# A change to a kernel

A Trainium2 kernel in Tile. Each change is traced through the code before it is run; then its result is given, and at the end why.

## The inputs

From the reference program:

~~~python
kernel_name = 'mk_conv_attn_hybrid_d2_conv_nchw256_7828d5'
~~~

The reference program's inputs, by name, type and shape:

~~~text
x: float32 [8, 256, 32, 32]
L0_conv_w_qkv: float32 [256, 1536]
L0_conv_b_qkv: float32 [1536]
L0_conv_w_out: float32 [512, 256]
L0_conv_b_out: float32 [256]
L1_attn_W: float32 [256, 256]
L1_ffn_router_w: float32 [8, 256]
L1_ffn_w1: float32 [8, 256, 256]
L1_ffn_b1: float32 [8, 256]
L1_ffn_w2: float32 [8, 256, 256]
L1_ffn_b2: float32 [8, 256]
~~~

## The kernel

This version passes the check below. Parts that the changes do not touch are left out, as marked.

~~~python
from contextlib import ExitStack, nullcontext
import concourse.bass as bass
import concourse.tile as tile
from concourse import mybir
from concourse.bass import ts
from concourse.masks import make_identity
from concourse._compat import with_exitstack
from concourse.ap import dram_disjoint_views
F32 = mybir.dt.float32
I32 = mybir.dt.int32
AF = mybir.ActivationFunctionType
ALU = mybir.AluOpType
# ... lines 13 to 30 left out
):
    nc = tc.nc
    P = 128
    B, C, S = x.shape
    E, D, FF = w1.shape
    INNER = w_out.shape[0]
    DK = 64
    SCALE = DK ** (-0.5)
    NCC = C // P
    NT = S // P
    NH2 = S // 512
    NPAIR = INNER // P
    NFC = FF // P
    GROUPS = [list(range(B - 1))]
    R = 2
    BR = R * P
    WROW = NCC * FF + NFC * D + NFC + D
    NWB = 3
    NXB = NWB + 1
    dram = ctx.enter_context(tc.tile_pool(name="dram", bufs=1, space=bass.MemoryType.DRAM))
    const = ctx.enter_context(tc.tile_pool(name="const", bufs=1))
    one = ctx.enter_context(tc.tile_pool(name="one", bufs=1))
    two = ctx.enter_context(tc.tile_pool(name="two", bufs=2))
    four = ctx.enter_context(tc.tile_pool(name="four", bufs=4))
    expp = ctx.enter_context(tc.tile_pool(name="expp", bufs=6))
    small = ctx.enter_context(tc.tile_pool(name="small", bufs=6))
    rowp = ctx.enter_context(tc.tile_pool(name="rowp", bufs=3))
    keep = ctx.enter_context(tc.tile_pool(name="keep", bufs=8))
    ps_big = ctx.enter_context(tc.tile_pool(name="ps_big", bufs=3, space=bass.MemoryType.PSUM))
    ps_acc = ctx.enter_context(tc.tile_pool(name="ps_acc", bufs=2, space=bass.MemoryType.PSUM))
    def big(name):
        return ps_big.tile([P, 1024], F32, tag="big", name=name)
    def acc(name):
        return ps_acc.tile([P, 512], F32, tag="acc", name=name)
# ... lines 65 to 67 left out
    for _ in range(3):
# ... lines 69 to 73 left out
    wqkv = const.tile([P, NCC, 3, INNER], F32, name="wqkv")
    w_raw = one.tile([P, NCC, 3 * INNER], F32, tag="res", name="w_raw")
    next_x = two.tile([P, NCC, S], F32, tag="xT", name="xT_0")
    for cc in range(NCC):
        nc.sync.dma_start(next_x[:, cc, :], x[0, ts(cc, P), :])
        nc.sync.dma_start(w_raw[:, cc, :], w_qkv[ts(cc, P), :])
    for t in (2, 0, 1):
        for cc in range(NCC):
            copy = nc.scalar.copy if cc == 0 else nc.vector.tensor_copy
# ... lines 83 to 87 left out
    b_rows = two.tile([NPAIR, 2, P], F32, tag="xb", name="b_rows")
# ... lines 89 to 101 left out
    W_rows = two.tile([P, NCC, D], F32, tag="tr", name="W_rows")
# ... lines 103 to 107 left out
    ident = const.tile([P, P], F32, name="ident")
    make_identity(nc, ident)
    rank = const.tile([P, NT, E], F32, name="rank")
    for e in range(E):
        nc.gpsimd.memset(rank[:, :, e : e + 1], float(E - e))
# ... lines 113 to 116 left out
    NBMAX = max(2 * len(g) * S // BR + E - 1 for g in GROUPS)
# ... lines 118 to 131 left out
    before = const.tile([P, P], F32, name="before")
    nc.gpsimd.affine_select(
# ... lines 134 to 139 left out
        fill=0.0,
# ... lines 141 to 145 left out
    wbs = [const.tile([P, WROW], F32, name=f"wb_{i}") for i in range(NWB)]
    ps = acc("ps_bqk")
    for t in range(2):
        nc.tensor.transpose(ps[:, ts(t, NPAIR)], b_rows[:, t, :], ident[:NPAIR, :NPAIR])
# ... lines 150 to 154 left out
    ps = acc("ps_W")
    for ec in range(NCC):
        for dc in range(NCC):
            nc.tensor.transpose(
                ps[:, dc * D + ec * P : dc * D + (ec + 1) * P], W_rows[:, ec, ts(dc, P)], ident
            )
    WT = const.tile([P, NCC, D], F32, name="WT")
    nc.vector.tensor_copy(WT.rearrange("p dc e -> p (dc e)"), ps)
    ps = acc("ps_r")
    for dc in range(NCC):
        nc.tensor.transpose(ps[:, ts(dc, E)], r_rows[:, ts(dc, P)], ident[:E, :E])
    NG, GC = 4, P // 4
    rT = const.tile([P, NCC, GC], F32, name="rT")
    nc.vector.memset(rT, 0.0)
    nc.vector.tensor_copy(rT[:, :, :E], ps[:, : NCC * E].rearrange("p (dc e) -> p dc e", e=E))
    ps = acc("ps_b1")
    nc.tensor.transpose(ps[:, : E * NFC], b1_rows, ident[: E * NFC, : E * NFC])
    b1T = const.tile([P, E * NFC], F32, name="b1T")
    nc.vector.tensor_copy(b1T, ps[:, : E * NFC])
    NB = NT // NH2
    SQ = 32
    NQ = P // SQ
# ... lines 177 to 183 stand in the diff
            self.mv = small.tile([P, NT, 2], F32, tag="mv", name=f"mv_{name}")
            self.rstd = small.tile([P, NT], F32, tag="rstd", name=f"rstd_{name}")
        def blocks(self, first, end):
            t, mv, rstd = self.t, self.mv, self.rstd
            for i in range(first, end):
                st = small.tile(
                    [P, nc.vector.BN_STATS_DIM], F32, tag="st", name=f"st_{self.name}_{i}"
                )
                nc.vector.bn_stats(st, t[:, i, :])
                nc.vector.bn_aggr(mv[:, i, :], st)
            some = rstd[:, first:end]
            nc.vector.tensor_scalar_add(some, mv[:, first:end, 1], self.eps)
            nc.scalar.activation(some, some, AF.Sqrt)
            nc.vector.reciprocal(some, some)
            for i in range(first, end):
                written = nc.vector.tensor_scalar(
                    self.dst[:, i, :],
                    t[:, i, :],
                    mv[:, i, 0:1],
                    rstd[:, i : i + 1],
                    ALU.subtract,
                    ALU.mult,
                )
            return written
    def layer_norm(t, dst, eps, name):
        return Norm(t, dst, eps, name).blocks(0, NT)
    def to_channels(t, dst, name):
        for cc in range(NCC):
            pt = big(f"pt_{name}_{cc}")
            for i in range(NT):
                nc.tensor.transpose(pt[:, ts(i, P)], t[:, i, ts(cc, P)], ident)
            copied = nc.vector.tensor_copy(dst[:, cc, :], pt)
        return copied
    def prepare():
        zero = wbs[0][:, : 2 * D]
        with tc.issue_after(evicted[0, 0, 1].ins):
            nc.vector.memset(zero, 0.0)
        def fill(group):
            per = E * group.cap // (2 * P)
            return [
                nc.sync.dma_start(
                    group.rows.rearrange("(p c r) d -> p c (r d)", p=P, r=2)[:, c : c + 32],
                    zero.unsqueeze(1).to_broadcast([P, 32, 2 * D]),
                )
                for c in range(0, per, 32)
            ]
        first = fill(groups[0])[0]
        with tc.issue_after(first.ins):
            pack()
    def pack():
        wp = wpack.rearrange("(e p) c -> e p c", p=P)
        for dc in range(NCC):
            nc.sync.dma_start(
                wp[:, :, ts(dc, FF)], w1.rearrange("e (dc p) f -> dc e p f", p=P)[dc]
            )
        at = NCC * FF
        for fc in range(NFC):
            nc.sync.dma_start(
                wp[:, :, at + fc * D : at + (fc + 1) * D],
                w2.rearrange("e (fc p) d -> fc e p d", p=P)[fc],
            )
        at += NFC * D
        nc.sync.dma_start(
            wpack.rearrange("(e p) c -> p e c", p=P)[:, :, at : at + NFC],
            b1T.rearrange("p (e fc) -> p e fc", fc=NFC),
        )
        at += NFC
# ... lines 251 to 262 left out
    def project(b, xT, g, t, scalar=False):
        pq = big(f"pqk_{b}_{g}_{t}")
        dst = two.tile([P, S], F32, tag=f"qk{t}", name=f"qk{t}_{b}_{g}")
# ... lines 266 to 278 left out
    def project_pair(b, xT, g):
        pq = big(f"pqk_{b}_{g}")
        dsts, left = [], []
        for t in range(2):
            dst = two.tile([P, S], F32, tag=f"qk{t}", name=f"qk{t}_{b}_{g}")
# ... lines 284 to 298 left out
    class Begin:
        def __init__(self, b, xT):
            self.b, self.xT = b, xT
            self.v = None
            self.qks = [[]]
            self.todo = list(range(NT))
# ... lines 305 to 340 left out
    def nothing(*_):
        pass
    def load_squares(b):
        xs = one.tile([P, C // SQ, NH2, P], F32, tag="xa", name=f"xs_{b}")
# ... lines 345 to 349 left out
    def residual(b, xs):
        t1 = one.tile([P, NT, C], F32, tag="t1", name=f"t1_{b}")
# ... lines 352 to 358 left out
    def layer0(b, xT, begun, routing, xs):
        v, qks = begun.v, begun.qks
        array = None
        res = one.tile([P, NPAIR, S], F32, tag="res", name=f"res_{b}")
        steps = [(g, j) for g in range(NPAIR) for j in range(NT)]
        LAG = 2
        PROJECT = [(0, 3), *((g, 1) for g in range(1, NPAIR - 1))]
        seconds, turned = {}, {}
# ... lines 367 to 419 left out
        def divide(at):
            g, j = steps[at]
            rs = small.tile([P, 2], F32, tag="rs", name=f"rs_{b}_{g}_{j}")
# ... lines 423 to 431 left out
        def gather_values(at, turn):
# ... lines 433 to 437 left out
            for half in range(2):
                keys = ts(half, DK)
                n = (half + turn) % 2
                for h in range(2):
# ... lines 442 to 448 left out
                    if h == 0 and (j > 0 or turn > 0):
                        tc.add_manual_dep(mm.ins, past[1 - half].ins.name, BEHIND)
                turned[half] = relay.nop()
                tc.add_manual_dep(turned[half].ins, mm.ins.name, BEHIND)
# ... lines 453 to 457 left out
            if j == NT - 1:
                copied = [nc.scalar.copy(res[:, g, ts(n, 512)], po[n]) for n in range(NH2)]
            return mm
        last = len(steps) - 1
        def share(behind=None):
            try:
                return routing.send(behind)
            except StopIteration:
                return None
        for at in range(last + LAG + 1):
            g, j = steps[min(at, last)]
            early = at > LAG and j == 1 and (g, j) not in PROJECT
            if at <= last:
                with tc.issue_after(counted.ins) if counted else nullcontext():
                    score(at, 0, 0)
            if 0 < at <= last + 1:
                with tc.issue_after(counted.ins) if counted else nullcontext():
# ... lines 475 to 477 left out
            if at >= LAG:
                with tc.issue_after(counted.ins) if counted else nullcontext():
                    gather_values(at - LAG, 0)
                counted = None
            if at <= last:
                with tc.issue_after(seconds[1].ins) if 1 in seconds else nullcontext():
# ... lines 484 to 489 left out
                with tc.issue_after(seconds[0].ins):
                    ahead = divide(at - 1) if at > 0 else seconds[0]
                with tc.issue_after(ahead.ins):
                    first_max(at, 1)
            elif at == last + 1:
                divide(last)
# ... lines 496 to 500 left out
            if early:
                with tc.issue_after(copied[0].ins), tc.issue_after(copied[1].ins):
                    soften(at, 0)
            if at <= last and (g, j) in PROJECT:
                with tc.issue_after(firsts[at, 1].ins), tc.issue_after(array.ins):
# ... lines 506 to 508 left out
                if (g, j) == PROJECT[-1]:
                    with tc.issue_after(firsts[at, 1].ins):
                        t1 = residual(b, xs)
                if g == 0:
                    with tc.issue_after(mm.ins), tc.issue_after(firsts[at, 1].ins):
                        counted = share(pq)
                if b == B - 1 and (g, j) == PROJECT[-1]:
                    with tc.issue_after(firsts[at, 1].ins):
                        plan(groups[0])
            elif at <= last and (g, j) > PROJECT[1]:
                share(firsts[at, 1])
        for _ in routing:
            pass
        for i in range(NT):
            pr = acc(f"pr_{b}_{i}")
            for g in range(NPAIR):
                nc.tensor.matmul(
                    pr[:, :C], own(res[:, g, :], i), wo[:, g, :], start=(g == 0), stop=(g == NPAIR - 1)
# ... lines 527 to 533 stand in the diff
        nT = one.tile([P, NCC, S], F32, tag="nT", name=f"nT_{b}")
        to_channels(n1, nT, f"n1_{b}")
        fill("normed 1")
        xa = one.tile([P, NCC, S], F32, tag="xa", name=f"xa_{b}")
        for ec in range(NCC):
            px = big(f"px_{b}_{ec}")
            for dc in range(NCC):
                for n in range(NH2):
                    nc.tensor.matmul(
                        px[:, ts(n, 512)],
                        WT[:, dc, ts(ec, P)],
                        nT[:, dc, ts(n, 512)],
                        start=(dc == 0),
                        stop=(dc == NCC - 1),
                    )
            tick(("xa", ec), nc.vector.tensor_copy(xa[:, ec, :], px))
        t2 = t1
        def scores(i):
            psc = big(f"ps1_{b}_{i}")
            for ec in range(NCC):
                for n in range(NH2):
                    nc.tensor.matmul(
                        psc[:, ts(n, 512)],
                        xa[:, ec, ts(i, P)],
                        nT[:, ec, ts(n, 512)],
                        start=(ec == 0),
                        stop=(ec == NCC - 1),
                    )
            nmax = small.tile([P, 1], F32, tag="nmax", name=f"nmax_{b}_{i}")
            tick(("max", i), nc.vector.tensor_reduce(nmax, psc, AX.X, ALU.max, negate=True))
            ex = expp.tile([P, 1024], F32, tag="exps", name=f"ex1_{b}_{i}")
            ssum = small.tile([P, 1], F32, tag="ssum", name=f"ssum_{b}_{i}")
            nc.scalar.activation(ex, psc, AF.Exp, bias=nmax, scale=1.0, accum_out=ssum)
            return ex, ssum
        def turn(i, ex):
            sq = expp.tile([P, S], F32, tag="exps", name=f"sq_{b}_{i}")
            nc.vector.transpose(sq, ex)
            aT = expp.tile([P, S], F32, tag="exps", name=f"aT_{b}_{i}")
            to = aT.rearrange("p (m a q) -> p a m q", a=NQ, q=SQ)
            since = sq.rearrange("p (m k q) -> p k m q", k=NQ, q=SQ)
            for a in range(NQ):
                for k in range(NQ):
                    move = nc.sync.dma_start if (a + k) % 2 else nc.scalar.copy
                    move(to[ts(k, SQ), a], since[ts(a, SQ), k])
            return [aT[:, ts(m, P)] for m in range(NT)]
        def turn_now(i, ex):
            pt = big(f"pa_{b}_{i}")
            for m in range(NT):
                nc.tensor.transpose(pt[:, ts(m, P)], ex[:, ts(m, P)], ident)
            aT = two.tile([P, S], F32, tag="tr", name=f"aT_{b}_{i}")
# ... lines 584 to 590 stand in the diff
                    py[:, :D], aT[m], n1[:, m, :], start=(m == 0), stop=(m == NT - 1)
# ... lines 592 to 605 stand in the diff
            if i == 2:
                first, ex, ssum = pending.pop(0)
                mix(first, turn_now(first, ex), ssum)
            elif i > 2:
                mix(*pending.pop(0))
        fill("last weights")
        (last, ex, ssum) = pending.pop()
        ex = turn_now(last, ex)
        mix(*pending.pop())
        mix(last, ex, ssum)
# ... lines 616 to 622 stand in the diff
                    pl[ts(g, GC), :n],
                    rT[:, dc, :],
                    nT[:, dc, ts(g, n)],
                    start=(dc == 0),
                    stop=(dc == NCC - 1),
                )
        lT = two.tile([P, n], F32, tag="hb", name=f"lT_{b}")
# ... lines 630 to 640 stand in the diff
        l = tmp("g_l")
        nc.vector.tensor_copy(
            l.rearrange("p (g j) e -> p j g e", g=NG),
            pt[:, :n].rearrange("p (j g e) -> p j g e", g=NG, e=GC)[:, :, :, :E],
        )
        m = col("g_m")
        nc.vector.tensor_reduce(m, l, AX.X, ALU.max)
        p = tmp("g_p")
        nc.vector.tensor_sub(p, l, bcast(m, E))
        nc.scalar.activation(p, p, AF.Exp)
        yield
        z = col("g_z")
        nc.vector.tensor_reduce(z, p, AX.X, ALU.add)
        nc.vector.reciprocal(z, z)
        nc.vector.tensor_mul(p, p, bcast(z, E))
        def first_of_max(src, tag):
            top, best = col(f"{tag}_top"), col(f"{tag}_best")
# ... lines 658 to 664 stand in the diff
        top1, hot1 = first_of_max(p, "g_1")
        rest = tmp("g_rest")
        nc.vector.scalar_tensor_tensor(rest, hot1, -2.0, p, ALU.mult, ALU.add)
        top2, hot2 = first_of_max(rest, "g_2")
        total = col("g_total")
# ... lines 670 to 676 stand in the diff
    class Group:
        def __init__(self, n, items):
            self.n, self.items = n, items
            self.cap = len(items) * S
            self.nb = 2 * self.cap // BR + E - 1
            self.rows = dram.tile([E * self.cap, D], F32, name=f"rows_{n}")
            self.views = dram_disjoint_views(self.rows, 2 * NT * len(items))
            self.y = dram.tile([self.nb * BR, D], F32, name=f"y_{n}")
            self.sums = [dram.tile([P, NT, D], F32, name=f"sums_{b}") for b in items]
# ... lines 686 to 701 stand in the diff
        return n2, nT, l
    def dispatch(b, n2, l, group):
        gate, hots = yield from gates(b, l)
        def tmp(tag):
            return small.tile([P, NT, E], F32, tag=tag, name=f"{tag}_{b}", bufs=1)
        both = tmp("d_both")
        nc.vector.tensor_add(both, hots[0], hots[1])
        pcn, others = yield
        flat = both.rearrange("p i e -> p (i e)")
        for at, what in enumerate((before, ones)):
            counted = nc.tensor.matmul(
                pcn[:, ts(at, NT * E)], what, flat, start=True, stop=True
            )
            for ins in others:
                tc.declare_no_dep(counted.ins, ins, reason="the other bank")
        cn = small.tile([P, 2, NT, E], F32, tag="d_cn", name=f"d_cn_{b}", bufs=1)
        nc.vector.tensor_copy(cn.rearrange("p t i e -> p (t i e)"), pcn[:, : 2 * NT * E])
        yield counted
        per = small.tile([P, E, NT], F32, tag="d_per", name=f"d_per_{b}", bufs=1)
        nc.vector.tensor_copy(per, cn[:, 1].rearrange("p i e -> p e i"))
        upto = small.tile([P, E, NT], F32, tag="d_upto", name=f"d_upto_{b}", bufs=1)
        nc.vector.tensor_tensor_scan(
# ... lines 724 to 727 left out
            ALU.mult,
            ALU.add,
        )
        rows = tmp("d_rows")
        nc.vector.tensor_sub(rows.rearrange("p i e -> p e i"), upto, per)
        nc.vector.tensor_add(rows, rows, cn[:, 0])
        counts = keep.tile([P, E], F32, tag="counts", name=f"counts_{b}")
        if group.counts is None:
            nc.vector.tensor_copy(counts, upto[:, :, NT - 1])
        else:
            nc.vector.tensor_add(
                rows, rows, group.counts.unsqueeze(1).to_broadcast([P, NT, E])
# ... lines 740 to 744 left out
        for k in range(2):
            hot = hots[k]
            sel = tmp("d_sel")
            nc.vector.tensor_mul(sel, hot, rows)
            row = keep.tile([P, NT], F32, tag=f"row{k}", name=f"row{k}_{b}")
            nc.vector.tensor_reduce(row, sel, AX.X, ALU.add)
            nc.vector.tensor_mul(sel, hot, e_iota.unsqueeze(1).to_broadcast([P, NT, E]))
            exp = keep.tile([P, NT], F32, tag=f"exp{k}", name=f"exp{k}_{b}")
            nc.vector.tensor_reduce(exp, sel, AX.X, ALU.add)
            to = small.tile([P, NT], F32, tag="d_to", name=f"d_to_{b}_{k}", bufs=2)
            nc.vector.scalar_tensor_tensor(to, exp, float(group.cap), row, ALU.mult, ALU.add)
            kept.append((row, exp))
            at = small.tile([P, NT], I32, tag=f"d_at{k}", name=f"d_at{k}_{b}", bufs=1)
            nc.vector.tensor_copy(at, to)
            ats.append(at)
        group.kept[b] = gate, kept
        for k in range(2):
            for i in range(NT):
                behind = yield
                view = group.views[2 * (NT * group.items.index(b) + i) + k]
                scatter = nc.gpsimd.indirect_dma_start(
                    out=view[:, :],
                    out_offset=bass.IndirectOffsetOnAxis(ap=ats[k][:, i : i + 1], axis=0),
                    in_=n2[:, i, :],
                    in_offset=None,
                )
                if behind is not None:
                    tc.add_manual_dep(scatter.ins, behind.ins.name, BEHIND)
    def plan(group):
        n, nb, cap = group.n, group.nb, group.cap
        counts = group.counts
        steps = cap // BR
        def tmp(tag, shape, dtype=F32):
            return small.tile([P, *shape], dtype, tag=tag, name=f"{tag}_{n}", bufs=1)
# ... lines 779 to 787 left out
        blocks = tmp("p_blocks", [E])
# ... lines 789 to 794 left out
        of = b_iota[:, :nb].unsqueeze(2).to_broadcast([P, nb, E])
# ... lines 796 to 819 left out
        same = tmp("p_same", [nb])
# ... lines 821 to 830 left out
    def places(group):
        first = group.first
        for b in group.items:
            gate, kept = group.kept[b]
            ats = []
            for k, (row, exp) in enumerate(kept):
                hot = small.tile([P, NT, E], F32, tag="d_sel", name=f"p_hot_{b}_{k}", bufs=1)
# ... lines 838 to 853 left out
    def experts(group):
# ... lines 855 to 857 left out
        def fetch(b):
            wb = wbs_x[b % NXB]
# ... lines 860 to 867 left out
            xr = rowp.tile([P, R, D], F32, tag="xr", name=f"xr_{n}_{b}")
# ... lines 869 to 874 left out
            px = big(f"px_{n}_{b}")
            for dc in range(NCC):
                for r in range(R):
                    nc.tensor.transpose(px[:, ts(dc * R + r, P)], xr[:, r, ts(dc, P)], ident)
            xb = two.tile([P, NCC, BR], F32, tag="xb", name=f"xb_{n}_{b}")
            nc.vector.tensor_copy(xb.rearrange("p c t -> p (c t)"), px[:, : NCC * BR])
            return xb
        def hidden(b, xb):
            wb = wbs_x[b % NXB]
            ph = big(f"ph_{n}_{b}")
            for fc in range(NFC):
                for dc in range(NCC):
                    nc.tensor.matmul(
                        ph[:, ts(fc, BR)],
                        wb[:, dc * FF + fc * P : dc * FF + (fc + 1) * P],
                        xb[:, dc, :],
                        start=(dc == 0),
                        stop=(dc == NCC - 1),
                    )
            hT = two.tile([P, NFC, BR], F32, tag=f"qk{b % 2}", name=f"hb_{n}_{b}")
            at = NCC * FF + NFC * D
            for fc in range(NFC):
                nc.scalar.activation(
                    hT[:, fc, :],
                    ph[:, ts(fc, BR)],
                    AF.Gelu,
                    bias=wb[:, at + fc : at + fc + 1],
                    scale=1.0,
                )
            return hT
        def collect(b, hT):
            wb = wbs_x[b % NXB]
            py = acc(f"pe_{n}_{b}")
            at = NCC * FF
            for r in range(R):
                for fc in range(NFC):
                    nc.tensor.matmul(
                        py[:, ts(r, D)],
                        hT[:, fc, ts(r, P)],
                        wb[:, at + fc * D : at + (fc + 1) * D],
                        start=(fc == 0),
                        stop=(fc == NFC - 1),
                    )
            at += NFC * D + NFC
            yb = two.tile([P, R, D], F32, tag="yb", name=f"yb_{n}_{b}")
            added = nc.vector.tensor_add(
                yb,
                py.rearrange("p (r d) -> p r d", d=D),
                wb[:, at : at + D].unsqueeze(1).to_broadcast([P, R, D]),
            )
            nc.sync.dma_start(group.y[ts(b, BR), :].rearrange("(p r) d -> p r d", r=R), yb)
            if b == NXB:
                with tc.issue_after(added.ins):
                    places(group)
        rows, hiddens = {}, {}
        for b in range(group.nb + 2):
            if b - 1 in rows:
                hiddens[b - 1] = hidden(b - 1, rows.pop(b - 1))
            if b < group.nb:
# ... lines 934 to 955 stand in the diff
            self.units = [(b, i) for b in group.items for i in range(NT)]
            self.yks = [
                two.tile([P, self.SLOTS // 2, 2, D], F32, tag="xT", name=f"yk_{n}")
                for n in range(2)
            ]
            self.sent, self.added = 0, 0
            self.pairs, self.totals = [], []
            self.whole = []
        def slot(self, at):
            return self.yks[at // (self.SLOTS // 2) % 2][:, at % (self.SLOTS // 2)]
        def load(self, n):
            b = self.group.items[n]
            if n % 2 == 0:
                self.pair = one.tile(
                    [P, 2, NT, D], F32, tag=("v", "res")[n // 2 % 2], name=f"o_{b}"
                )
            self.totals.append(self.pair[:, n % 2])
# ... lines 973 to 981 stand in the diff
                ins = nc.gpsimd.indirect_dma_start(
                    out=self.slot(at)[:, k, :],
                    out_offset=None,
                    in_=self.group.y[:, :],
                    in_offset=bass.IndirectOffsetOnAxis(
                        ap=self.group.kept[b][1][k][:, i : i + 1], axis=0
                    ),
                )
                if behind is not None:
# ... lines 991 to 999 stand in the diff
            gate = self.group.kept[b][0]
            total = self.totals[n]
            for k in range(2):
                nc.vector.scalar_tensor_tensor(
                    total[:, i, :],
                    self.slot(at)[:, k, :],
                    gate[:, k, i : i + 1],
                    total[:, i, :],
                    ALU.mult,
                    ALU.add,
# ... lines 1010 to 1012 left out
            if i == NT - 1:
                self.whole += [(b, total, n) for n in range(NH2)]
        def begin(self):
            self.load(0)
            for _ in range(2):
                self.gather()
        def tick(self, place, behind=None):
            added, sent, stored = self.PLACES.get(place, (0, 0, 0))
            if added:
                with tc.issue_after(behind.ins):
                    for _ in range(added):
                        self.add()
            for _ in range(sent):
                self.gather(behind)
            for _ in range(stored):
                if self.whole:
                    b, total, n = self.whole.pop(0)
                    store(b, total, n)
    def store(b, total, n):
        oT = two.tile([P, D // SQ, P], F32, tag="qk1", name=f"oT_{b}_{n}")
        nc.vector.transpose(
            oT.rearrange("p g (t i) -> p i g t", i=NB),
            total[:, ts(n, NB), :].rearrange("p i (g c) -> p i g c", c=SQ),
        )
        dst = out[b].rearrange("(g c) (n a k) -> n a c g k", c=SQ, n=NH2, a=NQ)
# ... lines 1038 to 1046 stand in the diff
            )
            nc.sync.dma_start(
# ... lines 1049 to 1099 stand in the diff
                    ph[:, ts(fc, 512)],
                    AF.Gelu,
                    bias=b1T[:, e * NFC + fc : e * NFC + fc + 1],
# ... lines 1103 to 1112 stand in the diff
                            py[:, ts(j, D)],
                            hT[:, fc, ts(i + j, P)],
                            wb[:, NCC * FF + fc * D : NCC * FF + (fc + 1) * D],
                            start=(fc == 0),
# ... lines 1117 to 1145 stand in the diff
    prepare()
    routing = (nothing(_) for _ in ())
    for b in range(B):
        xT = next_x
        if b + 1 < B:
            next_x = load_x(b + 1)
        if b > 0:
            xs = load_squares(b)
        t1 = layer0(b, xT, begun, routing, xs)
        if b + 1 < B:
            begun = Begin(b + 1, next_x)
            t2 = attend(b, t1, begun.at)
            n2, _, l = normed(b, t2, begun.at)
# ... lines 1159 to 1176 stand in the diff
    "L0_conv_w_qkv",
    "L0_conv_b_qkv",
    "L0_conv_w_out",
    "L0_conv_b_out",
    "L1_attn_W",
    "L1_ffn_router_w",
    "L1_ffn_w1",
# ... lines 1184 to 1187 left out
def kernel(**inputs):
# ... lines 1189 to 1192 left out
    shape = inputs["x"].shape
    flat = (shape[0], shape[1], shape[2] * shape[3])
    arrays, args = {}, []
    for name in _INS:
        a = _np.ascontiguousarray(inputs[name])
        if name == "x":
            a = a.reshape(flat)
        arrays[f"in_{name}_dram"] = a
        args.append(
            nc.dram_tensor(
                f"in_{name}_dram", a.shape, mybir.dt.from_np(a.dtype), kind="ExternalInput"
            ).ap()
        )
    args.append(nc.dram_tensor("out_0_dram", flat, F32, kind="ExternalOutput").ap())
# ... lines 1207 to 1209 left out
    return r.results[0]["out_0_dram"].reshape(shape)
~~~

## The check

Each version is built for the chip and then run in the instruction-level simulator with its race detector on. The run must end, and the outputs must be finite and agree with the reference within bounds. A version can fail by a data race, a semaphore race, a deadlock, NaN or inf, wrong values, a read of memory that it has not written, or a refusal by the build. The simulator fills memory that was never written with NaN and refuses most reads of bytes that still belong to an earlier tile. Tile gives a tile its slot at its first write; tiles of one tag take their slots in the order in which the code first writes them, while other ready work may be reordered; a deadlock over slots is found when the kernel is built.

## Change 1, to the kernel above

~~~diff
--- before.py
+++ after.py
@@ -177,7 +177,7 @@
     def own(t, i):
         return t.rearrange("c (n p i) -> c n i p", n=NH2, i=NB)[:, i // NB, i % NB, :]
     def bcast(t, n):
-        return t.unsqueeze(2).to_broadcast([P, NT, n])
+        return t.unsqueeze(2).to_broadcast([P, t.shape[1], n])
     class Norm:
         def __init__(self, t, dst, eps, name):
             self.t, self.dst, self.eps, self.name = t, dst, eps, name
@@ -527,7 +527,7 @@
                 )
             nc.vector.tensor_add(t1[:, i, :], pr[:, :C], t1[:, i, :])
         return t1
-    def attend(b, t1, fill, tick=nothing):
+    def attend(b, t1, fill, tick=nothing, after=nothing):
         n1 = one.tile([P, NT, D], F32, tag="n", name=f"n1_{b}")
         layer_norm(t1, n1, 1e-5, f"a{b}")
         fill("norm 1")
@@ -584,7 +584,8 @@
             nc.vector.tensor_copy(aT, pt)
             return [aT[:, ts(m, P)] for m in range(NT)]
         def mix(i, aT, ssum):
-            ahead = fill("last products") if i == NT - 1 else None
+            if i == NT - 1:
+                fill("last products")
             py = acc(f"py_{b}_{i}")
             for m in range(NT):
                 nc.tensor.matmul(
@@ -592,14 +593,15 @@
                 )
             rs = small.tile([P, 1], F32, tag="rs1", name=f"rs1_{b}_{i}")
             nc.vector.reciprocal(rs, ssum)
-            with tc.issue_after(ahead.ins) if ahead else nullcontext():
-                mixed = nc.vector.scalar_tensor_tensor(
-                    t2[:, i, :], py[:, :D], rs, t1[:, i, :], ALU.mult, ALU.add
-                )
+            mixed = nc.vector.scalar_tensor_tensor(
+                t2[:, i, :], py[:, :D], rs, t1[:, i, :], ALU.mult, ALU.add
+            )
             tick(("mixed", i), mixed)
+            after("mixed", i)
         pending = []
         for i in range(NT):
             ex, ssum = scores(i)
+            after("scores", i)
             if 0 < i < NT - 1:
                 ex = turn(i, ex)
             pending.append((i, ex, ssum))
@@ -616,7 +618,7 @@
         return t2
     def logits(b, nT):
         pl = acc(f"pl_{b}")
-        n = S // NG
+        n = nT.shape[2] // NG
         for dc in range(NCC):
             for g in range(NG):
                 nc.tensor.matmul(
@@ -630,11 +632,12 @@
         nc.scalar.copy(lT, pl[:, :n])
         return lT
     def gates(b, lT):
+        n = lT.shape[1]
+        nt = NG * n // P
         def tmp(tag):
-            return small.tile([P, NT, E], F32, tag=tag, name=f"{tag}_{b}", bufs=1)
+            return small.tile([P, nt, E], F32, tag=tag, name=f"{tag}_{b}", bufs=1)
         def col(tag):
-            return small.tile([P, NT], F32, tag=tag, name=f"{tag}_{b}", bufs=1)
-        n = S // NG
+            return small.tile([P, nt], F32, tag=tag, name=f"{tag}_{b}", bufs=1)
         pt = acc(f"plT_{b}")
         for j in range(n // P):
             nc.tensor.transpose(pt[:, ts(j, P)], lT[:, ts(j, P)], ident)
@@ -658,7 +661,7 @@
             hot = tmp(f"{tag}_hot")
             nc.vector.tensor_reduce(top, src, AX.X, ALU.max)
             nc.vector.tensor_tensor(hot, src, bcast(top, E), ALU.is_equal)
-            nc.vector.tensor_mul(hot, hot, rank)
+            nc.vector.tensor_mul(hot, hot, rank[:, :nt])
             nc.vector.tensor_reduce(best, hot, AX.X, ALU.max)
             nc.vector.tensor_tensor(hot, hot, bcast(best, E), ALU.is_equal)
             return top, hot
@@ -670,7 +673,7 @@
         nc.vector.tensor_add(total, top1, top2)
         nc.vector.tensor_scalar_max(total, total, 1e-12)
         nc.vector.reciprocal(total, total)
-        gate = keep.tile([P, 2, NT], F32, tag="gate", name=f"gate_{b}")
+        gate = keep.tile([P, 2, nt], F32, tag="gate", name=f"gate_{b}")
         nc.vector.tensor_mul(gate[:, 0], top1, total)
         nc.vector.tensor_mul(gate[:, 1], top2, total)
         return gate, (hot1, hot2)
@@ -686,16 +689,12 @@
             self.counts = None
             self.kept = {}
     groups = [Group(n, items) for n, items in enumerate(GROUPS)]
-    def normed(b, t2, fill, tick=nothing, norm=None):
-        if norm is None:
-            n2 = one.tile([P, NT, D], F32, tag="n", name=f"n2_{b}")
-            tick("normed", layer_norm(t2, n2, 1e-5, f"f{b}"))
-        else:
-            n2 = norm.dst
-            tick("normed", norm.blocks(NT - 1, NT))
+    def normed(b, t2, fill):
+        n2 = one.tile([P, NT, D], F32, tag="n", name=f"n2_{b}")
+        layer_norm(t2, n2, 1e-5, f"f{b}")
         fill("norm 2")
         nT = one.tile([P, NCC, S], F32, tag="nT", name=f"n2T_{b}")
-        tick("turned", to_channels(n2, nT, f"n2_{b}"))
+        to_channels(n2, nT, f"n2_{b}")
         nc.gpsimd.tensor_add(t2, t2, n2)
         fill("normed 2")
         l = logits(b, nT)
@@ -934,22 +933,17 @@
                 rows[b] = fetch(b)
             if b - 2 in hiddens:
                 collect(b - 2, hiddens.pop(b - 2))
+            yield b
     class Results:
         SLOTS = 8
         PLACES = {
-            **{("xa", ec): (0, 1, 0) for ec in range(2)},
-            ("max", 0): (0, 1, 0),
-            **{("max", i): (0, 1, 0) for i in range(1, 8)},
-            ("mixed", 0): (4, 2, 0),
-            **{("mixed", i): (3, 2, 1 if i > 2 else 0) for i in range(1, 7)},
-            "gates": (3, 3, 0),
-            ("dense", 0): (1, 3, 2),
-            ("dense", 1): (3, 2, 0),
-            **{("dense", k): (3 - k % 2, 3 - k % 2, 1) for k in range(2, 10)},
-            ("dense", 10): (3, 2, 1),
-            ("dense", 11): (2, 0, 1),
-            ("dense", 12): (3, 0, 2),
-            ("dense", 13): (0, 0, 2),
+            **{("max", i): (0, 2, 0) for i in range(3, 6)},
+            **{("max", i): (0, 1, 0) for i in range(6, 8)},
+            **{("mixed", i): (2, 2, 0) for i in range(1, 3)},
+            **{("mixed", i): (1, 1, 1) for i in range(3, 7)},
+            **{("gates", n): (1, 1, 1) for n in range(2)},
+            **{("dense", k): (4, 4, 1) for k in range(0, 10)},
+            **{("dense", k): (2, 2, 1) for k in range(10, 16)},
         }
         def __init__(self, group):
             self.group = group
@@ -973,9 +967,8 @@
             nc.sync.dma_start(self.totals[n], self.group.sums[n])
         def gather(self, behind=None):
             at = self.sent
-            if at == len(self.units):
+            if at == min(len(self.units), self.added + self.SLOTS):
                 return
-            assert at < self.added + self.SLOTS
             self.sent += 1
             b, i = self.units[at]
             for k in range(2):
@@ -991,9 +984,8 @@
                     tc.add_manual_dep(ins.ins, behind.ins.name, BEHIND)
         def add(self):
             at = self.added
-            if at == len(self.units):
+            if at == min(len(self.units), self.sent):
                 return
-            assert at < self.sent
             self.added += 1
             b, i = self.units[at]
             n = at // NT
@@ -1038,9 +1030,31 @@
         for a in range(NQ):
             queue = nc.scalar if b == B - 1 and a % 2 else nc.sync
             queue.dma_start(dst[n, a], oT[ts(a, SQ)])
-    def dense(b, t2, norm, tick):
-        def weights(e):
-            wb = wbs[e % NWB]
+    class Dense:
+        HALF = NT // NH2
+        def __init__(self, b, t2, tick):
+            self.b, self.t2, self.tick = b, t2, tick
+            forth = [(0, e) for e in range(E)]
+            self.steps = forth + [(1, e) for e in reversed(range(E))]
+            self.wb = {s: wbs[s % NWB] for s in range(E)}
+            self.next = {s: s + NWB for s in range(E - NWB)}
+            for s in range(E, 2 * E):
+                back = 2 * E - 1 - s
+                if s < E + NWB:
+                    self.wb[s] = self.wb[back]
+                else:
+                    self.wb[s] = self.wb[s - NWB]
+                    self.next[s - NWB] = s
+            self.b2_rows = two.tile([E, D], F32, tag="xb", name="b2_rows")
+            nc.sync.dma_start(self.b2_rows, b2)
+            for s in range(NWB):
+                self.weights(s)
+            self.n2 = one.tile([P, NT, D], F32, tag="xa", name=f"n2_{b}")
+            self.norms = Norm(t2, self.n2, 1e-5, f"f{b}")
+            self.nT, self.all_gates, self.l = {}, {}, {}
+            self.at, self.pending = 0, None
+        def weights(self, s):
+            wb, e = self.wb[s], self.steps[s][1]
             nc.sync.dma_start(
                 wb[:, : NCC * FF].rearrange("p (dc f) -> p dc f", f=FF),
                 w1[e].rearrange("(dc p) f -> p dc f", p=P),
@@ -1049,51 +1063,67 @@
                 wb[:, NCC * FF : NCC * FF + NFC * D].rearrange("p (fc d) -> p fc d", d=D),
                 w2[e].rearrange("(fc p) d -> p fc d", p=P),
             )
-        b2_rows = two.tile([E, D], F32, tag="xb", name="b2_rows")
-        nc.sync.dma_start(b2_rows, b2)
-        for e in range(NWB):
-            weights(e)
-        _, nT, l = normed(b, t2, tick, tick, norm)
-        routing = gates(b, l)
-        while True:
-            try:
-                next(routing)
-            except StopIteration as end:
-                gate, hots = end.value
-                break
-        all_gates = small.tile([P, NT, E], F32, tag="d_both", name=f"all_gates_{b}", bufs=1)
-        second = small.tile([P, NT, E], F32, tag="d_rows", name=f"second_{b}", bufs=1)
-        nc.vector.tensor_mul(all_gates, hots[0], bcast(gate[:, 0], E))
-        nc.vector.tensor_mul(second, hots[1], bcast(gate[:, 1], E))
-        tick("gates", nc.vector.tensor_add(all_gates, all_gates, second))
-        def biases():
-            pg = big(f"pg_{b}")
-            for i in range(NT):
-                nc.tensor.transpose(pg[:E, ts(i, P)], all_gates[:, i, :], ident)
-            gT = two.tile([E, S], F32, tag="tr", name=f"gT_{b}")
-            nc.scalar.copy(gT, pg[:E, :])
-            for i in range(0, NT, 2):
-                pb = acc(f"pb_{b}_{i}")
-                for j in range(2):
-                    nc.tensor.matmul(
-                        pb[:, ts(j, D)], gT[:, ts(i + j, P)], b2_rows, start=True, stop=True
+        def norm(self, n):
+            self.norms.blocks(n * self.HALF, (n + 1) * self.HALF)
+        def turned(self, n):
+            pt = big(f"pt_n2_{n}")
+            for cc in range(NCC):
+                for i in range(self.HALF):
+                    nc.tensor.transpose(
+                        pt[:, ts(cc * self.HALF + i, P)],
+                        self.n2[:, n * self.HALF + i, ts(cc, P)],
+                        ident,
                     )
-                nc.vector.tensor_add(
-                    t2[:, i : i + 2, :], t2[:, i : i + 2, :], pb.rearrange("p (j d) -> p j d", d=D)
-                )
-        def hidden(e, n):
-            wb = wbs[e % NWB]
-            ph = big(f"pdh_{e}_{n}")
+            pool, tag = ((two, "tr"), (one, "nT"))[n]
+            nT = pool.tile([P, NCC, 512], F32, tag=tag, name=f"n2T_{n}")
+            nc.vector.tensor_copy(nT.rearrange("p c t -> p (c t)"), pt)
+            half = slice(n * self.HALF, (n + 1) * self.HALF)
+            nc.gpsimd.tensor_add(self.t2[:, half], self.t2[:, half], self.n2[:, half])
+            self.nT[n] = nT
+            self.l[n] = logits(f"{self.b}_{n}", nT)
+        def gates(self, n):
+            routing = gates(f"{self.b}_{n}", self.l.pop(n))
+            while True:
+                try:
+                    next(routing)
+                except StopIteration as end:
+                    gate, hots = end.value
+                    break
+            shape = [P, self.HALF, E]
+            both = small.tile(shape, F32, tag=("d_both", "d_cn")[n], name=f"all_gates_{n}", bufs=1)
+            second = small.tile(shape, F32, tag="d_rows", name=f"second_{n}", bufs=1)
+            nc.vector.tensor_mul(both, hots[0], bcast(gate[:, 0], E))
+            nc.vector.tensor_mul(second, hots[1], bcast(gate[:, 1], E))
+            done = nc.vector.tensor_add(both, both, second)
+            self.all_gates[n] = both
+            self.tick(("gates", n), done)
+        def biases(self, n):
+            pg = big(f"pg_{n}")
+            for i in range(self.HALF):
+                nc.tensor.transpose(pg[:E, ts(i, P)], self.all_gates[n][:, i, :], ident)
+            gT = two.tile([E, 512], F32, tag="xb", name=f"gT_{n}")
+            nc.scalar.copy(gT, pg[:E, :512])
+            pb = big(f"pb_{n}")
+            for i in range(self.HALF):
+                nc.tensor.matmul(
+                    pb[:, ts(i, D)], gT[:, ts(i, P)], self.b2_rows, start=True, stop=True
+                )
+            half = self.t2[:, n * self.HALF : (n + 1) * self.HALF].rearrange("p i d -> p (i d)")
+            nc.vector.tensor_add(half, half, pb)
+        def hidden(self, s):
+            n, e = self.steps[s]
+            wb = self.wb[s]
+            ph = big(f"pdh_{s}")
             for fc in range(NFC):
                 for dc in range(NCC):
                     nc.tensor.matmul(
                         ph[:, ts(fc, 512)],
                         wb[:, dc * FF + fc * P : dc * FF + (fc + 1) * P],
-                        nT[:, dc, ts(n, 512)],
+                        self.nT[n][:, dc],
                         start=(dc == 0),
                         stop=(dc == NCC - 1),
                     )
-            hT = two.tile([P, NFC, 512], F32, tag="qk0", name=f"dh_{e}_{n}")
+            hT = two.tile([P, NFC, 512], F32, tag="qk0", name=f"dh_{s}")
             for fc in range(NFC):
                 nc.scalar.activation(
                     hT[:, fc, :],
@@ -1103,10 +1133,11 @@
                     scale=1.0,
                 )
             return hT
-        def collect(e, n, hT):
-            wb = wbs[e % NWB]
-            for i in range(0, NT // NH2, 2):
-                py = acc(f"pdy_{e}_{n}_{i}")
+        def collect(self, s, hT):
+            n, e = self.steps[s]
+            wb, t2 = self.wb[s], self.t2
+            for i in range(0, self.HALF, 2):
+                py = acc(f"pdy_{s}_{i}")
                 for j in range(2):
                     for fc in range(NFC):
                         nc.tensor.matmul(
@@ -1117,29 +1148,28 @@
                             stop=(fc == NFC - 1),
                         )
                 for j in range(2):
-                    block = n * (NT // NH2) + i + j
+                    block = n * self.HALF + i + j
                     added = nc.vector.scalar_tensor_tensor(
                         t2[:, block, :],
                         py[:, ts(j, D)],
-                        all_gates[:, block, e : e + 1],
+                        self.all_gates[n][:, i + j, e : e + 1],
                         t2[:, block, :],
                         ALU.mult,
                         ALU.add,
                     )
-            tick(("dense", e * NH2 + n), added)
-            if n == NH2 - 1 and e + NWB < E:
-                weights(e + NWB)
-            if e == E - 1:
-                store(b, t2, n)
-        pending = None
-        for at, (e, n) in enumerate((e, n) for e in range(E) for n in range(NH2)):
-            now = (e, n, hidden(e, n))
-            if at == 2:
-                biases()
-            if pending is not None:
-                collect(*pending)
-            pending = now
-        collect(*pending)
+            self.tick(("dense", s), added)
+            if s in self.next:
+                self.weights(self.next[s])
+            if s % E == E - 1:
+                store(self.b, t2, n)
+        def step(self):
+            now = None
+            if self.at < len(self.steps):
+                now = self.at, self.hidden(self.at)
+            if self.pending is not None:
+                self.collect(*self.pending)
+            self.pending = now
+            self.at += 1
     begun = Begin(0, next_x)
     begun.all()
     xs = load_squares(0)
@@ -1159,18 +1189,37 @@
             nc.sync.dma_start(groups[0].sums[b], t2)
             routing = dispatch(b, n2, l, groups[0])
             continue
-        experts(groups[0])
+        blocks = experts(groups[0])
+        for _ in range(groups[0].nb + 2 - 2):
+            next(blocks)
         others = Results(groups[0])
-        others.begin()
-        norm = None
-        def fill(place):
-            nonlocal norm
-            others.tick(place)
-            if place == "last products":
-                norm = Norm(t1, one.tile([P, NT, D], F32, tag="xa", name=f"n2_{b}"), 1e-5, f"f{b}")
-                return norm.blocks(0, NT - 1)
-        t2 = attend(b, t1, fill, others.tick)
-        dense(b, t2, norm, others.tick)
+        last = Dense(b, t1, others.tick)
+        def after(what, i):
+            if what == "scores" and i in (1, 2):
+                next(blocks)
+                if i == 2:
+                    assert next(blocks, None) is None
+                    others.begin()
+            elif (what, i) == ("mixed", 3):
+                last.norm(0)
+            elif (what, i) == ("mixed", 4):
+                last.turned(0)
+            elif (what, i) == ("mixed", 5):
+                last.gates(0)
+                last.step()
+            elif (what, i) == ("mixed", 6):
+                last.step()
+        attend(b, t1, nothing, others.tick, after)
+        last.norm(1)
+        last.biases(0)
+        last.step()
+        last.turned(1)
+        last.step()
+        last.gates(1)
+        last.step()
+        last.biases(1)
+        while last.pending is not None:
+            last.step()
         assert others.added == len(others.units) and not others.whole
 _INS = [
     "x",
~~~

### Trace

1. Hunks in order.
- `bcast` takes its middle size from `t.shape[1]`.
- `attend` gains `after`, called behind `scores(i)` and `mix(i)`; the `issue_after(ahead.ins)` on the mixing write goes.
- `logits`, `gates`, `rank[:, :nt]` and the `gate` tile take their size from the operand.
- `normed` loses its `tick` and `norm` arguments.
- `experts` yields once per block.
- `PLACES` is rewritten; `gather` and `add` clamp instead of asserting.
- `dense` becomes the class `Dense`: tags `xb`, `xa`, `tr`, `nT`, `d_both`, `d_cn`, `d_rows`, `qk0`, the PSUM tags `big` and `acc`, and the weight buffers `wbs`.
- The main loop calls the first `Dense` steps and the last two expert blocks from inside the last `attend`.

2. Sizes. `big` is [P, 1024] and `to_channels` puts NT transposes of 128 columns into it, so NT = 8 and S = 1024. The `expp` tile `sq` of [P, S] takes the transpose of `ex`, [P, 1024], which agrees. NH2 = 2 and HALF = 4. `PLACES` has dense keys 0 to 15 for 2E steps, so E = 8.

3. Half-size routing shapes. `turned(n)` makes nT [P, NCC, 512], so `n = nT.shape[2] // NG` = 128, lT is [P, 128] and nt = 4·128/128 = 4. The view `pt[:, :n].rearrange("p (j g e) -> p j g e", ...)` then has j = 1, g = 4, e = 32, and `l` is [P, 4, 8]. `rank[:, :nt]` is [P, 4, 8], and `bcast(m, E)` reads 4 from `t.shape[1]`. For the full size, nt = 4·256/128 = 8, as before. The shapes close.

4. Expert blocks. `range(group.nb + 2)` yields nb + 2 times; nb are taken before `Dense`, one after `scores(1)`, one after `scores(2)`, and `assert next(blocks, None) is None` then ends the generator. The count closes. `others.begin()` comes after the last `collect`, and the first gather key is `("max", 3)`, later than that. So every `group.y` write is traced before a gather reads it.

5. Weight buffers. Does `Dense.__init__` overwrite a buffer that a remaining block reads? `self.weights(s)` writes `wbs[0]` to `wbs[2]` before the trailing `hidden(nb-1)`, `collect(nb-2)` and `collect(nb-1)` are traced. With nb = 8(B-1) + 7, the blocks nb-1 and nb-2 use `wbs_x` indices 2 and 1 modulo 4. The lines that define `wbs_x` and decide whether those last blocks carry tokens are left out. The question stays open as a value risk; it is not a matter of order, since Tile keeps the traced order of writes and reads.

6. Results counts. Adds: mixed 1 and 2 give 4, mixed 3 to 6 give 4, gates give 2, dense 0 to 9 give 40, dense 10 to 15 give 12: 62 at most. The units number 8(B-1). `gather` is held at `self.added + self.SLOTS`, and `add` at `self.sent`, so neither overruns a slot. No fault is shown here.

7. Order of calls in the last `attend`. `pending` after `scores(0)`, `scores(1)`, `scores(2)` is [0, 1, 2]; at i = 2 `mix(0)` runs. At i = 3 `mix(1)`, i = 4 `mix(2)`, i = 5 `mix(3)`, i = 6 `mix(4)`, i = 7 `mix(5)`; after the loop `mix(6)` and `mix(7)`. So the callbacks fall thus:
- `scores(5)`, `mix(3)`, then `last.norm(0)`;
- `scores(6)`, `mix(4)`, then `last.turned(0)`;
- `scores(7)`, `mix(5)`, then `last.gates(0)` and `last.step()`.

8. Data of `norm(0)`. It reads t1 blocks 0 to 3 (`t2 = t1`), which `mix(0)` to `mix(3)` have written by then. The data closes. The destination is `self.n2 = one.tile([P, NT, D], F32, tag="xa", ...)`.

9. Who holds the slot of `xa`? Pool `one` has bufs=1. The tile `xa = one.tile([P, NCC, S], F32, tag="xa", name=f"xa_{b}")` in `attend` is first written before `scores(0)`, so it takes the slot ahead of n2, although n2's `tile()` call came earlier. Each `scores(i)` reads it: `xa[:, ec, ts(i, P)]`. Its release depends on all its accessors, `scores(6)` and `scores(7)` included. The first write of n2, the `tensor_scalar` in `blocks(0, 4)`, must therefore wait for the matmuls of `scores(7)`, which are traced two trips later.

10. Does that wait alone stop anything? Not by itself: `scores(6)` and `scores(7)` do not read n2, and other ready work may pass the waiting VectorE instruction. The statistics in `mv` and `rstd` use other tags. So the question moves to whether `scores(7)` needs something that follows n2.

11. It does, through PSUM tag `big`. At i = 6 `turned(0)` makes `pt = big(f"pt_n2_{n}")` and its first write is `nc.tensor.transpose(pt[...], self.n2[:, n * self.HALF + i, ts(cc, P)], ident)`, which reads n2. Next, at i = 7, `scores` makes `psc = big(f"ps1_{b}_{i}")`. Tiles of one tag are first written in the order of the code, so `ps1_7` may not be written before `pt_n2_0`. Three slots in `ps_big` do not change that order.

12. The cycle then reads: `pt_n2_0`'s transpose waits for n2's write; n2's write waits for the release of `xa_b`; that release waits for the matmuls of `scores(7)`; those matmuls write `ps1_7`, which stands behind `pt_n2_0` in `big`. Nothing else frees `xa`, as its pool has one buffer.

13. Did the old code have this? There n2 with tag `xa` was first written in `fill("last products")`, called in `mix(7)`, after `scores(7)` was traced; its transposes in `big` came later still. The old order had no score tile behind them, so moving the norm to `("mixed", 3)` and the turn to `("mixed", 4)` creates the cycle.

14. Other tags. `nT` for n = 1 is written after `attend` has finished, so its wait on the earlier `nT` looks backward only. `b2_rows` holds one of the two `xb` slots, and `gT_0` and `gT_1` use the other in turn; no expert block fetches after it, because the trailing trips have b ≥ nb. `d_cn` and `d_both` serve the two halves separately. These close.

15. Weighing. The slot cycle through `xa` and `big` holds on every schedule and is met at the build, before any value is computed. The weight overwrite in step 5 is uncertain and could only appear at run time. The forecast is a deadlock found when the kernel is built.

Verdict before the run: it deadlocks (chance of passing: 6 in 100).

### Result

The version deadlocked.

~~~text
DeadlockException: Deadlock detected!
Tile o_6_18887 (needed by I-18888, InstDMACopy from kernel.py::967) is waiting for a slot of tag 'res' of pool 'one' (bufs=1); all of that tag's slots are held by o_2_18320.
Tile o_4_18627 (needed by I-18628, InstDMACopy from kernel.py::967) is waiting for a slot of tag 'v' of pool 'one' (bufs=1); all of that tag's slots are held by o_0_17817.
Tile n2_7_17669 (needed by I-18088, InstTensorScalarPtr from kernel.py::199) is waiting for a slot of tag 'xa' of pool 'one' (bufs=1); all of that tag's slots are held by xa_7_17731.
If the tiles on a line above must be live at the same time, raise bufs= for their tag or give some of them another tag.
  line 1256, in kernel: with tile.TileContext(nc) as tc:
~~~

## Trying a fix

Steps 9 to 12 found it: `n2_7` (I-18088, line 199) waits for the single `xa` slot that `xa_7` holds through `scores(7)`, behind `pt_n2_0`. `o_4` and `o_6` wait downstream. The early half needs other storage; an `exps` slot holds its 4 × 256 floats.

~~~diff
--- before.py
+++ after.py
@@ -1050,7 +1050,5 @@
             for s in range(NWB):
                 self.weights(s)
-            self.n2 = one.tile([P, NT, D], F32, tag="xa", name=f"n2_{b}")
-            self.norms = Norm(t2, self.n2, 1e-5, f"f{b}")
-            self.nT, self.all_gates, self.l = {}, {}, {}
+            self.n2, self.nT, self.all_gates, self.l = {}, {}, {}, {}
             self.at, self.pending = 0, None
         def weights(self, s):
@@ -1065,5 +1063,9 @@
             )
         def norm(self, n):
-            self.norms.blocks(n * self.HALF, (n + 1) * self.HALF)
+            pool, tag = ((expp, "exps"), (one, "xa"))[n]
+            self.n2[n] = pool.tile([P, self.HALF, D], F32, tag=tag, name=f"n2_{self.b}_{n}")
+            half = slice(n * self.HALF, (n + 1) * self.HALF)
+            name = f"f{self.b}_{n}"
+            Norm(self.t2[:, half], self.n2[n], 1e-5, name).blocks(0, self.HALF)
         def turned(self, n):
             pt = big(f"pt_n2_{n}")
@@ -1072,5 +1074,5 @@
                     nc.tensor.transpose(
                         pt[:, ts(cc * self.HALF + i, P)],
-                        self.n2[:, n * self.HALF + i, ts(cc, P)],
+                        self.n2[n][:, i, ts(cc, P)],
                         ident,
                     )
@@ -1079,5 +1081,5 @@
             nc.vector.tensor_copy(nT.rearrange("p c t -> p (c t)"), pt)
             half = slice(n * self.HALF, (n + 1) * self.HALF)
-            nc.gpsimd.tensor_add(self.t2[:, half], self.t2[:, half], self.n2[:, half])
+            nc.gpsimd.tensor_add(self.t2[:, half], self.t2[:, half], self.n2[n])
             self.nT[n] = nT
             self.l[n] = logits(f"{self.b}_{n}", nT)
~~~

The first half is written between `aT_5` and `ex1_6`. With `aT_4`, `aT_5`, `ex1_6`, `sq_6` and `aT_6` it makes six `exps` tiles, the pool's count, so no later score tile is needed to free it. The second half takes `xa` after `attend`. No slot grows. The remaining risks are a hidden second deadlock among the result loads, and step 5's early overwrite of the last expert weights, harmful only if those blocks carry tokens. Chance of passing: 80 in 100.

The patched version passed the check.

The run confirms that both halves fit their slots and that no second deadlock was hidden; the patched version was not run on a chip. The patch cures the fault and keeps the early norm and turn. It gives up one of the six `exps` slots from `norm(0)` until `turned(0)` has read the half, so score tiles have less room to run ahead. Step 5's overwrite is untouched, and no run tested it alone.

## Why change 1 failed

The rule that decides the case is the check's: a tile gets its slot at its first write, and tiles of one tag are first written in code order. With one buffer, a tile may wait only for readers that do not themselves wait for it.

Before the change, `n2` was first written in `fill("last products")`, called from `mix(7)`. All score tiles of `big` then stood ahead of its transposes, so its wait looked only backward.

On a chip. The build stops while the instructions are being ordered, so no program exists and nothing reaches a chip.

The trace in hindsight. Steps 9 to 12 decided it, and they hold. Recounted: `mix(3)` and `mix(4)` fall in trips 5 and 6; `nb` is 2·7·1024/256 + 7 = 63, and blocks 62 and 61 give indices 2 and 1 modulo 4.

The last image's index, 7, gives B = 8, which step 6 lacked: 56 units against at most 62 adds, and the patched version meets the final assert. The result loads were left as they were, so their waits were consequences.

Step 5 rested on the left-out `wbs_x` lines. The patched version keeps the same order and passes, so that order shows no wrong value in this check; whether the last blocks carry tokens is not printed. Step 2 inferred E from `PLACES`. Step 1 says that `experts` yields once per block, which is not exact: it yields once per trip of its loop, nb + 2 = 65 times for 63 blocks, as step 4 counts.

To carry over. When a change moves a tile's first write earlier, find the tile whose slot it must take; with one buffer that is the tag's previous tile. Then check whether any remaining use of that tile waits, for example through data, through a slot or the first-write order of any tag, or through an added order such as `issue_after`, for an instruction that needs the moved tile. Here the use is `scores(7)`, which waits through the order of `big`.
